# A change to a kernel

A Trainium2 kernel in raw Bass. Each change is traced through the code before it is run; then its result is given, and at the end why.

## The kernel

This version passes the check below. Parts that the changes do not touch are left out, as marked.

~~~python
import concourse.bass as bass
from concourse import mybir
from contextlib import ExitStack
# ... lines 4 to 10 stand in the diff
    N, D = x.shape
    F = W1.shape[1]
    HID = w1.shape[1]
    E = src.shape[0]
    TILES = math.ceil(N / P)
    LAST = N - (TILES - 1) * P
# ... lines 17 to 23 stand in the diff
    PAD_NODE = TILES * P - 1
    GROUP = 14
# ... lines 26 to 28 left out
    assert D == KD * P and F == P and HID == KH * P and GROUPS * GROUP == TILES and PAIRS <= P
    assert 0 < EDGES_IN_LAST <= ROW and PAD_NODE >= N
    ctx = ExitStack()
    with ctx:
        def sb(name, shape, dt=f32):
            return ctx.enter_context(nc.sbuf_tensor(name, shape, dt))
        def sem(name):
            return ctx.enter_context(nc.semaphore(name))
        table = [nc.dram_tensor(f"table{i}", [TILES * P, F], f32).ap() for i in range(2)]
# ... lines 38 to 46 stand in the diff
        rstd = sb("rstd", [P, TILES])
# ... lines 48 to 55 stand in the diff
        crow = sb("crow", [P, D])
        b1row = sb("b1row", [P, F])
        wrrow = sb("wrrow", [P, D])
        fb2row = sb("fb2row", [P, D])
        fb1col = sb("fb1col", [P, KH])
        brcol = sb("brcol", [P, 1])
# ... lines 62 to 68 stand in the diff
            if start is not None:
                at[0] = start
            n = math.prod(dims)
            words = n if dt != bf16 else n // 2
            v = arena[:, at[0]:at[0] + words]
            at[0] += words
            assert at[0] <= ARENA, at[0]
            if dt != f32:
                v = v.bitcast(dt)
            names = " ".join("abcd"[:len(dims)])
            sizes = {"abcd"[i]: dims[i] for i in range(len(dims))}
            return v if len(dims) == 1 else v.rearrange(f"p ({names}) -> p {names}", **sizes)
        oh_r = carve(2, PAIR, P, dt=bf16, start=0)
        oh_q = carve(2, PAIR, TILES, dt=bf16)
        r_of = carve(CHUNKS)
# ... lines 84 to 90 stand in the diff
        Wv = carve(KD, D)
        Wq = carve(KD, D)
        WqT = carve(KD, D)
        xn = carve(D)
        xT = carve(KD, P)
        ET = carve(KD, P)
        En = carve(KD, P)
        Gs = carve(KD, D)
        GT = carve(KD, D)
        lam = carve(KD, D)
        bvrow = carve(D)
        bqb = carve(KD, P)
        fw1 = carve(KD, HID, start=after_S)
        fw2 = carve(KH, D)
        xnD = carve(D)
        x1 = carve(D)
# ... lines 107 to 113 left out
        lower = carve(P)
        cmp_ = carve(TILES)
        gt = carve(TILES)
        eq = carve(TILES)
        colsum = carve(TILES)
        before = carve(TILES)
        selw = carve(TILES)
        zer = carve(TILES)
        accf = acc[:, :, :].rearrange("p t f -> p (t f)")
        src_rows_i = accf[:, 0:ROW].bitcast(i32)
        src_rows = accf[:, ROW:2 * ROW]
        dst_rows_i = accf[:, 2 * ROW:3 * ROW].bitcast(i32)
        dst_rows = accf[:, 3 * ROW:4 * ROW]
        HG = GROUP // 2
        STEPS = TILES // HG
        SLOTS = TILES * F // (HG * D)
# ... lines 130 to 136 stand in the diff
        statsA = sb("statsA", [P, GROUP, 6])
        mean2 = sb("mean2", [P, GROUP])
        ssq = sb("ssq", [P, GROUP])
        dif = sb("dif", [P, GROUP])
        bank = [ctx.enter_context(nc.psum_tensor(f"bank{i}", [P, 512], f32)) for i in range(8)]
        visit_sum = [bank[0], bank[1]]
        pT, pK, pE, pG = bank[2], bank[3], bank[4], bank[5]
        pY1, pY = bank[3], bank[4]
# ... lines 145 to 152 left out
        s_const = sem("constants_made")
# ... lines 154 to 168 left out
        s_sq = sem("sqrt_degrees_ready")
# ... lines 170 to 183 stand in the diff
        s_sum = [sem(f"visit_summed{i}") for i in range(2)]
        s_fl = [sem(f"visits_added{i}") for i in range(2)]
# ... lines 186 to 214 left out
        s_lTe = sem("ff_lnT_evacuated")
# ... lines 216 to 221 stand in the diff
        s_cnt = sem("selection_counts")
# ... lines 223 to 229 left out
        table_t = [t.rearrange("(t p) f -> p t f", p=P) for t in table]
        out_t = out[0:(TILES - 1) * P, :].rearrange("(t p) d -> p t d", p=P)
        SMALL_LOADS = 14
        def row(ap, n=P):
# ... lines 234 to 248 stand in the diff
            full = (PAIRS - 1) * ROW
            for rows_i, e in ((dst_rows_i, dst), (src_rows_i, src)):
                sp.dma_start(rows_i[0:PAIRS - 1, :], e[0:full].rearrange("(p e) -> p e", e=ROW)).then_inc(s_edges, 16)
                sp.dma_start(rows_i[PAIRS - 1:PAIRS, 0:EDGES_IN_LAST],
                             e[full:E].rearrange("(a e) -> a e", a=1)).then_inc(s_edges, 16)
            sp.wait_ge(s_tail_zero, 1)
            sp.dma_start(xs[0:LAST, TILES - 1, :], x[(TILES - 1) * P:N, :]).then_inc(s_xtail, 16)
            with sp.Fori(0, GROUPS - 1) as g:
                sp.dma_start(xs[:, ds(g * GROUP, GROUP), :], x_tiles[:, ds(g * GROUP, GROUP), :]).then_inc(s_x, 16)
                sp.wait_ge(s_x, g * 16 + 16)
                sp.sem_inc(s_passed_sp, 1)
            sp.dma_start(xs[:, TILES - GROUP:TILES - 1, :],
                         x_tiles[:, TILES - GROUP:TILES - 1, :]).then_inc(s_x, 16)
            with sp.Fori(0, GROUPS) as g:
                sp.wait_ge(s_scaled, g + 1)
                sp.dma_start(table_t[0][:, ds(g * GROUP, GROUP), :], acc[:, ds(g * GROUP, GROUP), :]).then_inc(s_tab1, 16)
            with sp.Fori(0, TILES) as t:
                sp.wait_ge(s_fin, t + 1)
                sp.dma_start(table_t[1][:, ds(t, 1), :], acc[:, ds(t, 1), :]).then_inc(s_tab2, 16)
# ... lines 268 to 270 left out
            sp.sem_inc(s_basew, 16)
            with sp.Fori(0, TILES) as t:
                sp.wait_ge(s_base, t + 1)
                sp.dma_start(base_t[:, ds(t, 1), :], base.rearrange("p (a d) -> p a d", a=1)).then_inc(s_basew, 16)
            sp.wait_ge(s_basew, 16 * (TILES + 1))
            sp.wait_ge(s_wd, TILES)
# ... lines 277 to 298 left out
        def _(pool):
            pool.memset(dst_rows_i[0:PAIRS, EDGES_IN_LAST:ROW], PAD_NODE).then_inc(s_pad, 1)
            pool.memset(src_rows_i[0:PAIRS, EDGES_IN_LAST:ROW], 0).then_inc(s_pad, 1)
            pool.memset(xs[:, TILES - 1, :], 0.0).then_inc(s_tail_zero, 1)
            pool.memset(ident[:, :], 0.0).then_inc(s_issue, 1)
            pool.wait_ge(s_issue, 1)
            pool.affine_select(out=ident[:, :], in_=ident[:, :], compare_op=ALU.not_equal, fill=1.0, base=0,
                               pattern=[[-1, P]], channel_multiplier=1).then_inc(s_const, 1)
            pool.iota(iota_n[:, :], [[1, P]], base=0, channel_multiplier=0,
# ... lines 308 to 328 stand in the diff
            gather_layer(1)
        @block.scalar
        def _(act):
            act.dma_start(gW1[:, :, :], W1.rearrange("(k p) f -> p k f", p=P)).then_inc(s_small, 16)
            act.dma_start(gW2[:, :], W2).then_inc(s_small, 16)
            act.dma_start(b1row[:, :], row(b1)).then_inc(s_small, 16)
            act.dma_start(crow[:, :], row(b2)).then_inc(s_small, 16)
            act.dma_start(wrrow[:, :], row(wr.rearrange("d o -> (d o)"))).then_inc(s_small, 16)
            act.dma_start(fb2row[:, :], row(fb2)).then_inc(s_small, 16)
# ... lines 338 to 344 left out
            for e in range(2):
                for b in range(PAIR // 4):
# ... lines 347 to 349 left out
                    to = (dst_of if e == 0 else src_idx)[:, 0:CHUNKS].rearrange("p (g c) -> p g c", c=PAIR)
                    act.activation(to[:, :, 4 * b:4 * b + 4], view, ACT.Copy).then_inc(s_eTe, 1)
            def tile_a(g, j, first):
# ... lines 353 to 355 left out
                act.activation(xnA[:, j % 2, :], xs[:, ds(n, 1), :].rearrange("p a d -> p (a d)"), ACT.Identity,
                               bias=nmr[:, ds(n, 1)], scale=rstd[:, ds(n, 1)]).then_inc(s_xnA, 1)
# ... lines 358 to 390 left out
            def mix(t, n):
                act.wait_ge(s_mG, t + 1)
                act.activation(xn, xs[:, ds(t, 1), :].rearrange("p a d -> p (a d)"), ACT.Identity,
                               bias=nmr[:, ds(t, 1)], scale=rstd[:, ds(t, 1)]).then_inc(s_mxn, 1)
# ... lines 395 to 415 left out
            with act.Fori(0, TILES) as t:
                act.activation(xnD, xs[:, ds(t, 1), :].rearrange("p a d -> p (a d)"), ACT.Identity,
                               bias=nmr[:, ds(t, 1)], scale=rstd[:, ds(t, 1)]).then_inc(s_dxn, 1)
# ... lines 419 to 430 left out
        def _(pe):
            pe.wait_ge(s_const, 3)
            for e in range(2):
                pe.wait_ge(s_rowsf, e + 1)
                rows = (dst_rows, src_rows)[e]
# ... lines 436 to 475 left out
            with pe.Fori(1, GROUPS) as g:
                group(g, False)
            def degrees(gg, first, last_gg):
                for par in range(2):
                    pe.wait_ge(s_oh, gg * 2 + par + 1)
                    for c in range(PAIR):
                        last = nc.tensor.matmul(pDeg[:, 0:TILES], oh_r[:, par, c, :], oh_q[:, par, c, :],
                                                start=(first and par == 0 and c == 0),
                                                stop=(last_gg and par == 1 and c == PAIR - 1))
# ... lines 485 to 487 left out
            with pe.Fori(1, PAIRS // 2 - 1) as gg:
# ... lines 489 to 514 stand in the diff
                        last = nc.tensor.matmul(pK[:, e * P:(e + 1) * P], Wk[:, k, e * P:(e + 1) * P], xT[:, k, :],
                                                start=(k == 0), stop=(k == KD - 1))
                last.then_inc(s_mK, 1)
            def mix_2(t):
                pe.wait_ge(s_mE, t + 1)
                for k in range(KD):
                    last = nc.tensor.transpose(pE[:, k * P:(k + 1) * P], ET[:, k, :], ident[:, :])
                last.then_inc(s_mET, 1)
            def mix_3(t):
                pe.wait_ge(s_mEe, t + 1)
                for k in range(KD):
                    last = nc.tensor.matmul(pG[:, k * D:(k + 1) * D], En[:, k, :], xn, start=True, stop=True)
# ... lines 527 to 540 stand in the diff
                    last = nc.tensor.transpose(pT[:, k * D + c * P:k * D + (c + 1) * P], Gs[:, c, k * P:(k + 1) * P],
# ... lines 542 to 559 left out
            last.then_inc(s_m1, 1)
# ... lines 561 to 569 stand in the diff
                pe.wait_ge(s_dxn, t + 1)
                pe.wait_ge(s_aggs, t + 1)
                nc.tensor.transpose(pT[:, 0:P], aggs, ident[:, :])
# ... lines 573 to 578 stand in the diff
                    last = nc.tensor.matmul(pY1[:, 0:D], T3[:, k + 1, :], Pmix[:, k, :], start=False,
                                            stop=(k == KD - 1))
                last.then_inc(s_y1, 1)
            def ff_2(t):
                pe.wait_ge(s_ln, t + 1)
# ... lines 584 to 589 stand in the diff
                        last = nc.tensor.matmul(pH[h // 4][:, (h % 4) * P:(h % 4 + 1) * P],
                                                fw1[:, k, h * P:(h + 1) * P], T3[:, k, :],
                                                start=(k == 0), stop=(k == KD - 1))
                last.then_inc(s_h, 1)
            def ff_3(t):
                pe.wait_ge(s_H, t + 1)
# ... lines 596 to 616 stand in the diff
                pe.wait_ge(s_sel, 4 + 4 * i)
# ... lines 618 to 623 left out
        def _(dve):
            steps = [0]
            def link(ins):
                steps[0] += 1
                ins.then_inc(s_dve, 1)
                dve.wait_ge(s_dve, steps[0])
# ... lines 630 to 639 left out
            dve.tensor_copy(rng[0:PAIRS, :], rng_i[0:PAIRS, :]).then_inc(s_rngdone, 1)
# ... lines 641 to 647 stand in the diff
                                     bank[6][0:1, (2 + h) * P:(2 + h) * P + PAIRS]))
            dve.memset(zero_r, 0.0)
            dve.memset(one_r, 1.0)
            link(dve.scalar_tensor_tensor(cnt_r, hi_r, 1.0, lo_r, ALU.add, ALU.subtract))
            link(dve.tensor_tensor_scan(vin_r, cnt_r, zero_r, 0.0, ALU.add, ALU.add))
# ... lines 653 to 667 stand in the diff
                for j in range(GROUP):
                    last = dve.bn_stats(statsA[:, j, :],
                                        xs[:, ds(g * GROUP + j, 1), :].rearrange("p a d -> p (a d)"))
# ... lines 671 to 673 left out
                dve.tensor_tensor(mean2[:, :], me, mo, ALU.add)
                dve.tensor_tensor(ssq[:, :], se, so, ALU.add)
                dve.tensor_tensor(dif[:, :], me, mo, ALU.subtract).then_inc(s_bn, 1)
                dve.wait_ge(s_bn, g * 3 + 2)
                dve.scalar_tensor_tensor(dif[:, :], dif[:, :], float(D) / 4, dif[:, :], ALU.mult, ALU.mult)\
                   .then_inc(s_bn, 1)
                dve.wait_ge(s_bn, g * 3 + 3)
                dve.tensor_tensor(ssq[:, :], ssq[:, :], dif[:, :], ALU.add).then_inc(s_mvA, 1)
                dve.wait_ge(s_sdA, g + 1)
                gs = ds(g * GROUP, GROUP)
                dve.reciprocal(rstd[:, gs], rstd[:, gs]).then_inc(s_drel[0], 1)
                dve.wait_ge(s_drel[0], g + 1)
                dve.scalar_tensor_tensor(nmr[:, gs], mean2[:, :], -0.5, rstd[:, gs],
                                         ALU.mult, ALU.mult).then_inc(s_rstd, 1)
            with dve.Fori(0, GROUPS) as g:
                stats_of_group(g)
            dve.wait_ge(s_eTe, 4)
            r_i, q_i = r_of.bitcast(i32), q_of.bitcast(i32)
            link(dve.tensor_copy(r_i, dst_of[:, :]))
            link(dve.tensor_scalar(q_i, r_i, 7, None, ALU.arith_shift_right))
            link(dve.tensor_scalar(r_i, r_i, 127, None, ALU.bitwise_and))
            link(dve.tensor_copy(q_of, q_i))
            link(dve.tensor_copy(r_of, r_i))
            dve.wait_ge(s_const, 4)
            def one_hots(gg, first):
# ... lines 699 to 709 stand in the diff
                one_hots(gg, False)
# ... lines 711 to 713 left out
            for g in range(GROUPS):
                gs = slice(g * GROUP, (g + 1) * GROUP)
                dve.tensor_tensor(acc[:, gs, :], acc[:, gs, :],
# ... lines 717 to 723 stand in the diff
            dve.wait_ge(s_tab1, 16 * GROUPS)
            for layer in range(2):
                for q in range(2):
                    dve.sem_inc(s_Su[layer][q], TILES + 1)
                    dve.sem_inc(s_S[layer][q], TILES)
# ... lines 729 to 760 stand in the diff
                dve.scalar_tensor_tensor(a, a, di, b1row[:, :], ALU.mult, ALU.add).then_inc(s_fin0, 1)
                dve.wait_ge(s_fin0, t + 1)
                dve.tensor_scalar(a, a, 0.0, di, ALU.max, ALU.mult).then_inc(s_fin, 1)
            def mix_1(t, n):
                k = [0]
                def step(ins):
                    k[0] += 1
                    ins.then_inc(s_mch, 1)
                    dve.wait_ge(s_mch, t * 5 + k[0])
                dve.wait_ge(s_mK, t + 1)
                step(dve.tensor_reduce(sm[:, 28:30], pK[:, 0:D].rearrange("p (k n) -> p k n", k=KD)[:, :, 0:n], AX.X,
                                       ALU.max))
                step(dve.tensor_tensor(sm[:, 28:30], sm[:, 28:30], sm[:, 14:16], ALU.add))
                step(dve.tensor_tensor(sm[:, 30:32], sm[:, 28:30], sm[:, 16:18], ALU.max))
                dve.tensor_tensor(sm[:, 20:22], sm[:, 16:18], sm[:, 30:32], ALU.subtract)
                step(dve.tensor_tensor(sm[:, 24:26], sm[:, 14:16], sm[:, 30:32], ALU.subtract))
                step(dve.tensor_copy(sm[:, 16:18], sm[:, 30:32]))
                dve.sem_inc(s_mb, 1)
            def mix_3(t):
                dve.wait_ge(s_mE, t + 1)
                dve.tensor_tensor(sm[:, 18:20], sm[:, 18:20], sm[:, 22:24], ALU.mult).then_inc(s_mch2, 1)
                dve.wait_ge(s_mch2, t + 1)
                dve.tensor_tensor(sm[:, 18:20], sm[:, 18:20], sm[:, 26:28], ALU.add)
                dve.wait_ge(s_mG, t + 2)
                for k in range(KD):
                    last = dve.scalar_tensor_tensor(Gs[:, k, :], Gs[:, k, :], sm[:, 22 + k:23 + k],
# ... lines 787 to 800 stand in the diff
                pair_of_layer_1(g, P)
            dve.memset(ET[:, :, LAST:P], 0.0)
            with dve.Fori(TILES - 1, TILES) as g:
                pair_of_layer_1(g, LAST)
            dve.wait_ge(s_mu, TILES)
            link(dve.reciprocal(sm[:, 18:20], sm[:, 18:20]))
            for c in range(KD):
                last = dve.tensor_scalar(Gs[:, c, :], Gs[:, c, :], sm[:, 18 + c:19 + c], None, ALU.mult)
            last.then_inc(s_m3, 1)
            dve.tensor_copy(bqb, bc(sm[:, 12:14].rearrange("p (k a) -> p k a", a=1), [P, KD, P]))
            dve.wait_ge(s_m1, 3)
            link(dve.tensor_tensor(lam, pE[:, :].rearrange("p (c d) -> p c d", c=KD),
                                   bc(bvrow.rearrange("p (a d) -> p a d", a=1), [P, KD, D]), ALU.add))
# ... lines 814 to 818 left out
            dve.sem_inc(s_m3, 1)
            dve.wait_ge(s_m2, 3)
            link(dve.reciprocal(sm[:, 34:36], sm[:, 34:36]))
            link(dve.tensor_tensor(sm[:, 34:36], sm[:, 34:36], sm[:, 8:10], ALU.mult))
            link(dve.tensor_tensor(sm[:, 36:38], sm[:, 36:38], sm[:, 34:36], ALU.mult))
            link(dve.tensor_tensor(sm[:, 36:38], sm[:, 10:12], sm[:, 36:38], ALU.subtract))
            for c in range(KD):
                last = dve.tensor_scalar(lam[:, c, :], lam[:, c, :], sm[:, 34 + c:35 + c], sm[:, 36 + c:37 + c],
                                         ALU.mult, ALU.add)
            last.then_inc(s_m3, 1)
            dve.wait_ge(s_m1, 5)
            dve.wait_ge(s_m2, 4)
# ... lines 831 to 843 stand in the diff
                    self.k += 1
                    assert self.k <= Chain.PER
                    ins.then_inc(s_dch, 1)
                    dve.wait_ge(s_dch, t * Chain.PER + self.k)
            def ff_1(t, ch):
                ch.step(t, dve.tensor_scalar(aggs, acc[:, ds(t, 1), :].rearrange("p a f -> p (a f)"), dinv[:, ds(t, 1)],
                                             None, ALU.mult))
# ... lines 851 to 856 stand in the diff
                dve.sem_inc(s_passed, 1)
                dve.bn_aggr(mv[:, :], stats[:, :]).then_inc(s_var, 1)
# ... lines 859 to 864 stand in the diff
                dve.wait_ge(s_base, t + 1)
                ch.step(t, dve.tensor_tensor_reduce(out=x1, in0=ln, in1=wrrow[:, :], scale=1.0, scalar=0.0,
# ... lines 867 to 893 stand in the diff
                ins.then_inc(s_sel, 1)
                dve.wait_ge(s_sel, n_sel[0])
            key, cand, bits, msk = (sb_i for sb_i in (
                sm[:, 52:53].bitcast(i32), sm[:, 53:54].bitcast(i32), sm[:, 54:55].bitcast(i32),
                sm[:, 55:56].bitcast(i32)))
            dve.wait_ge(s_wd, TILES)
            dve.memset(ones_m, 1.0)
            dve.memset(zer, 0.0)
            dve.tensor_scalar(sm[:, 56:57], tile_base[:, TILES - 1:TILES], 0.0, None, ALU.mult)
            link(dve.tensor_copy(lower, ident[:, :]))
            link(dve.tensor_tensor_scan(lower, ident[:, :], bc(zer[:, 0:1], [P, P]), 0.0, ALU.add, ALU.add))
            link(dve.tensor_tensor(lower, lower, ident[:, :], ALU.subtract))
            link(dve.tensor_scalar(sm[:, 57:58], lower[:, LAST:LAST + 1], 1.0, 3.0e38, ALU.subtract, ALU.mult))
            link(dve.tensor_tensor(wts[:, TILES - 1:TILES], wts[:, TILES - 1:TILES], lower[:, LAST:LAST + 1], ALU.mult))
            sel(dve.tensor_tensor(wts[:, TILES - 1:TILES], wts[:, TILES - 1:TILES], sm[:, 57:58], ALU.add))
# ... lines 909 to 949 left out
def kernel(**inputs):
# ... lines 951 to 956 left out
    for name in _INS:
        a = _np.ascontiguousarray(inputs[name])
        arrays[f"in_{name}_dram"] = a
        args.append(nc.dram_tensor(f"in_{name}_dram", a.shape, _mybir.dt.from_np(a.dtype), kind="ExternalInput").ap())
    for i, (shape, dtype) in enumerate(_OUTS):
        dt = _mybir.dt.from_np(_np.dtype(dtype))
        args.append(nc.dram_tensor(f"out_{i}_dram", shape, dt, kind="ExternalOutput").ap())
# ... lines 964 to 967 left out
~~~

## The check

Each version is built for the chip and then run in the instruction-level simulator with its race detector on. The run must end, and the outputs must be finite and agree with the reference within bounds. A version can fail by a data race, a semaphore race, a deadlock, NaN or inf, wrong values, a read of memory that it has not written, or a refusal by the build. The simulator fills memory that was never written with NaN and refuses most reads of bytes that still belong to an earlier tile.

## Change 1, to the kernel above

~~~diff
--- before.py
+++ after.py
@@ -4,7 +4,7 @@
 import math
 def gps_layer_kernel(nc, x, src, dst, W1, b1, W2, b2, W_qk, b_qk, W_v, b_v, gamma, beta, attention_mask, wr, br,
                      w1, fb1, w2, fb2, out):
-    f32, bf16, i32 = mybir.dt.float32, mybir.dt.bfloat16, mybir.dt.int32
+    f32, bf16, i32, i16 = mybir.dt.float32, mybir.dt.bfloat16, mybir.dt.int32, mybir.dt.int16
     ALU, ACT, AX = mybir.AluOpType, mybir.ActivationFunctionType, mybir.AxisListType
     ds = bass.ds
     P = 128
@@ -17,7 +17,8 @@
     KD, KH = D // P, HID // P
     HALF = 8
     PAIR = 2 * HALF
-    PAIRS = 2 * math.ceil(math.ceil(E / (PAIR * P)) / 2)
+    PAIRS = 4 * math.ceil(math.ceil(E / (PAIR * P)) / 4)
+    SETS = 4
     ROW = PAIR * P
     CHUNKS = PAIRS * PAIR
     EDGES_IN_LAST = E - (PAIRS - 1) * ROW
@@ -38,9 +39,9 @@
         base_rows = nc.dram_tensor("base_rows", [TILES * P, D], f32).ap()
         xs = sb("xs", [P, TILES, D])
         acc = sb("acc", [P, TILES, F])
-        src_idx = sb("src_idx", [P, CHUNKS + PAIR], i32)
-        dst_of = sb("dst_of", [P, CHUNKS])
-        idx_now = sb("idx_now", [P, 2, PAIR], i32)
+        src_idx = sb("src_idx", [P, CHUNKS + 2 * PAIR], i16)
+        dst_of = sb("dst_of", [P, CHUNKS], i16)
+        idx_now = sb("idx_now", [P, SETS, PAIR], i32)
         ident = sb("ident", [P, P])
         iota_n = sb("iota_n", [P, P])
         tile_base = sb("tile_base", [P, TILES])
@@ -48,8 +49,7 @@
         nmr = sb("nmr", [P, TILES])
         dinv = sb("dinv", [P, TILES])
         wts = sb("wts", [P, TILES])
-        ctl = sb("ctl", [1, PAIRS, 6], i32)
-        released = sb("released", [1, PAIRS + 1], i32)
+        ctl = sb("ctl", [1, PAIRS + 1, 4], i32)
         gW1 = sb("gW1", [P, KD, F])
         gW2 = sb("gW2", [P, D])
         Pmix = sb("Pmix", [P, KD, D])
@@ -62,7 +62,7 @@
         epscol = sb("epscol", [P, 1])
         drel = sb("drel", [P, HALF])
         sm = sb("sm", [P, 64])
-        ARENA = 10300
+        ARENA = 12000
         arena = sb("arena", [P, ARENA])
         at = [0]
         def carve(*dims, dt=f32, start=None):
@@ -84,7 +84,7 @@
         q_of = carve(CHUNKS)
         xnA = carve(2, D)
         xTA = carve(2, D)
-        ring = carve(PAIR, F, start=0)
+        ring = carve(2 * PAIR, F, start=0)
         S = carve(HALF, P)
         after_S = at[0]
         Wk = carve(KD, D)
@@ -130,7 +130,7 @@
         tail = accf.rearrange("p (s j d) -> p s j d", s=SLOTS, j=HG)
         rng = sm[:, 0:4]
         rng_i = sb("rng_i", [P, 4], i32)
-        rrow = accf[0:1, 4 * ROW:4 * ROW + 16 * PAIRS].rearrange("p (r n) -> p r n", r=8)
+        rrow = accf[0:1, 4 * ROW:4 * ROW + 20 * PAIRS].rearrange("p (r n) -> p r n", r=10)
         stats = sb("stats", [P, 6])
         stats2 = sb("stats2", [P, 2, 6])
         mv = sb("mv", [P, 2])
@@ -170,14 +170,14 @@
         s_scaled = sem("table1_tiles_ready")
         s_tab1 = sem("table1_written")
         s_ctl = sem("control_table_ready")
-        s_idx = sem("indices_ready")
+        s_idx = [sem(f"indices_ready{i}") for i in range(2)]
         s_issue = sem("gathers_issued")
         s_dve = sem("vector_chain")
         s_bn = sem("x_stats_chain")
         s_passed_sp = sem("group_waits_passed")
         s_passed = sem("waits_passed")
         s_free = [sem(f"ring_half_free{i}") for i in range(2)]
-        s_gath = [[sem(f"gathered{i}_{h}") for h in range(2)] for i in range(2)]
+        s_gath = [[sem(f"gathered{i}_{h}") for h in range(4)] for i in range(2)]
         s_drel = [sem(f"relative_dst{i}") for i in range(2)]
         s_S = [[sem(f"S_ready{i}_{q}") for q in range(2)] for i in range(2)]
         s_Su = [[sem(f"S_free{i}_{q}") for q in range(2)] for i in range(2)]
@@ -216,6 +216,7 @@
         s_h = sem("ff_hidden_ready")
         s_H = sem("ff_gelu_ready")
         s_y = sem("ff_rows_ready")
+        s_yb = sem("ff_rows_biased")
         s_base = sem("base_rows_ready")
         s_basew = sem("base_rows_written")
         s_wd = sem("weighted_rows_ready")
@@ -234,15 +235,24 @@
             return ap.rearrange("(a n) -> a n", a=1).broadcast_to([n, ap.shape[0]])
         def bc(ap, shape):
             return ap.broadcast_to(shape)
-        def read_ctl(eng, g, h):
-            lo = eng.value_load(ctl[0:1, ds(g, 1), 3 * h], min_val=0, max_val=TILES - 1)
-            hi = eng.value_load(ctl[0:1, ds(g, 1), 3 * h + 1], min_val=1, max_val=TILES)
-            v0 = eng.value_load(ctl[0:1, ds(g, 1), 3 * h + 2], min_val=0, max_val=2 * PAIRS * TILES)
-            return lo, hi, v0
-        def read_released(eng, g):
-            a = eng.value_load(released[0:1, ds(g, 1)], min_val=0, max_val=TILES - 1)
-            b = eng.value_load(released[0:1, ds(g + 1, 1)], min_val=0, max_val=TILES - 1)
-            return a, b
+        def read_control(eng, engine_type, g):
+            _, words = nc.values_load_multi_w_load_instructions(
+                ctl[0:1, ds(g, 1), 0:3].rearrange("p a c -> p (a c)"), engines=[engine_type], min_val=0,
+                max_val=(1 << 31) - 1)
+            words = [eng.snap(w) for w in words]
+            def within(value, least, most):
+                return eng.snap(nc.s_assert_within(value, least, most))
+            batches = []
+            for w in words[0:2]:
+                lo = within((w >> 16) & 0xFF, 0, TILES - 1)
+                hi = within(w >> 24, 1, TILES)
+                batches.append((lo, hi, eng.snap(w & 0xFFFF)))
+            rel = words[2]
+            t0 = within(rel & 0x7F, 0, TILES - 1)
+            f0 = eng.snap((rel >> 7) & 1)
+            t1 = within((rel >> 8) & 0x7F, 0, TILES - 1)
+            f1 = eng.snap((rel >> 15) & 1)
+            return batches, (t0, f0), (t1, f1)
         @block.sync
         def _(sp):
             sp.wait_ge(s_pad, 2)
@@ -308,21 +318,22 @@
                       allow_small_or_imprecise_dtypes=True).then_inc(s_const, 1)
             pool.iota(tile_base[:, :], [[P, TILES]], base=0, channel_multiplier=0,
                       allow_small_or_imprecise_dtypes=True).then_inc(s_const, 1)
-            pool.memset(src_idx[:, CHUNKS:CHUNKS + PAIR], 0).then_inc(s_const, 1)
+            pool.memset(src_idx[:, CHUNKS:CHUNKS + 2 * PAIR], 0).then_inc(s_const, 1)
             def gather_layer(layer):
-                with pool.Fori(0, PAIRS // 2) as gg:
-                    for par in range(2):
-                        pool.wait_ge(s_idx, gg * 2 + (layer * (PAIRS + 1) + par + 1))
+                with pool.Fori(0, PAIRS // SETS) as gg:
+                    for i in range(SETS):
+                        pool.wait_ge(s_idx[layer], gg * SETS + (i + 1))
                         pool.sem_inc(s_issue, 1)
                         for h in range(2):
-                            pool.wait_ge(s_free[layer], gg * 4 + (2 * par + h + 1))
+                            pool.wait_ge(s_free[layer], gg * (2 * SETS) + (2 * i + h + 1))
                             pool.sem_inc(s_issue, 1)
+                            quarter = 2 * (i % 2) + h
                             for k in range(HALF):
                                 c = h * HALF + k
                                 pool.indirect_dma_start(
-                                    ring[:, c, :], None, table[layer],
-                                    bass.IndirectOffsetOnAxis(ap=idx_now[:, par, c:c + 1], axis=0),
-                                ).then_inc(s_gath[layer][h], 16)
+                                    ring[:, quarter * HALF + k, :], None, table[layer],
+                                    bass.IndirectOffsetOnAxis(ap=idx_now[:, i, c:c + 1], axis=0),
+                                ).then_inc(s_gath[layer][quarter], 16)
             pool.wait_ge(s_tab1, 16 * GROUPS)
             gather_layer(0)
             pool.wait_ge(s_tab2, 16 * TILES)
@@ -489,26 +500,31 @@
                 degrees(gg, False, False)
             degrees(PAIRS // 2 - 1, False, True)
             pe.wait_ge(s_ctl, 1)
-            def visits(layer, g, h):
-                lo, hi, v0 = read_ctl(pe, g, h)
-                with pe.Fori(lo, hi) as t:
-                    v = v0 + t
-                    pe.wait_ge(s_gath[layer][h], g * (16 * HALF) + 16 * HALF)
-                    pe.wait_ge(s_fl[layer], v + 1)
-                    for k in range(HALF):
-                        q = k // 4
-                        if k % 4 == 0:
-                            pe.wait_ge(s_S[layer][q], v + 1)
-                        last = nc.tensor.matmul(visit_sum[h][:, 0:F], S[:, k, :], ring[:, h * HALF + k, :],
-                                                start=(k == 0), stop=(k == HALF - 1))
-                        if k == 3:
-                            last.then_inc(s_Su[layer][0], 1)
-                    last.then_inc(s_sum[layer], 1)
+            def visit(layer, batch, gg, quarter, t):
+                v = batch[2] + t
+                h = quarter % 2
+                pe.wait_ge(s_gath[layer][quarter], gg * (16 * HALF) + 16 * HALF)
+                pe.wait_ge(s_fl[layer], v + 1)
+                for k in range(HALF):
+                    q = k // 4
+                    if k % 4 == 0:
+                        pe.wait_ge(s_S[layer][q], v + 1)
+                    last = nc.tensor.matmul(visit_sum[h][:, 0:F], S[:, k, :], ring[:, quarter * HALF + k, :],
+                                            start=(k == 0), stop=(k == HALF - 1))
+                    if k == 3:
+                        last.then_inc(s_Su[layer][0], 1)
+                last.then_inc(s_sum[layer], 1)
+            def other_visits(layer, batch, gg, quarter):
+                lo, hi, _ = batch
+                with pe.If(hi > lo + 1):
+                    with pe.Fori(lo + 1, hi) as t:
+                        visit(layer, batch, gg, quarter, t)
             def mix_1(t):
                 pe.wait_ge(s_mxn, t + 1)
                 for k in range(KD):
                     last = nc.tensor.transpose(pT[:, k * P:(k + 1) * P], xn[:, k * P:(k + 1) * P], ident[:, :])
                 last.then_inc(s_mT, 1)
+            def mix_keys(t):
                 pe.wait_ge(s_mTe, t + 1)
                 for e in range(KD):
                     for k in range(KD):
@@ -527,14 +543,24 @@
                 last.then_inc(s_mG, 1)
             pe.wait_ge(s_mz, 16 * 4)
             pe.sem_inc(s_mG, 1)
-            def pair_of_layer_1(g):
-                mix_1(g)
-                visits(0, g, 0)
-                mix_2(g)
-                visits(0, g, 1)
-                mix_3(g)
-            with pe.Fori(0, TILES) as g:
-                pair_of_layer_1(g)
+            def pair_of_layer_1(gg, par, mixing):
+                g = gg * 2 + par
+                (b0, b1), _, _ = read_control(pe, mybir.EngineType.PE, g)
+                if mixing:
+                    mix_1(g)
+                visit(0, b0, gg, 2 * par, b0[0])
+                if mixing:
+                    mix_keys(g)
+                other_visits(0, b0, gg, 2 * par)
+                visit(0, b1, gg, 2 * par + 1, b1[0])
+                if mixing:
+                    mix_2(g)
+                other_visits(0, b1, gg, 2 * par + 1)
+                if mixing:
+                    mix_3(g)
+            with pe.Fori(0, TILES // 2) as gg:
+                for par in range(2):
+                    pair_of_layer_1(gg, par, True)
             pe.wait_ge(s_m3, 1)
             for c in range(KD):
                 for k in range(KD):
@@ -561,9 +587,9 @@
             for c in range(KD):
                 last = nc.tensor.matmul(pT[:, 0:D], bqb[:, c, :], lam[:, c, :], start=(c == 0), stop=(c == KD - 1))
             last.then_inc(s_m1, 1)
-            with pe.Fori(TILES, PAIRS) as g:
-                visits(0, g, 0)
-                visits(0, g, 1)
+            with pe.Fori(TILES // 2, PAIRS // 2) as gg:
+                for par in range(2):
+                    pair_of_layer_1(gg, par, False)
             pe.wait_ge(s_mixed, 1)
             pe.wait_ge(s_fw, 32)
             def ff_1(t):
@@ -573,6 +599,7 @@
                 for k in range(KD):
                     last = nc.tensor.transpose(pT[:, (k + 1) * P:(k + 2) * P], xnD[:, k * P:(k + 1) * P], ident[:, :])
                 last.then_inc(s_dT, 1)
+            def ff_mixed(t):
                 pe.wait_ge(s_dTe, t + 1)
                 nc.tensor.matmul(pY1[:, 0:D], T3[:, 0, :], gW2[:, :], start=True, stop=False)
                 for k in range(KD):
@@ -584,6 +611,7 @@
                 for k in range(KD):
                     last = nc.tensor.transpose(pT[:, k * P:(k + 1) * P], ln[:, k * P:(k + 1) * P], ident[:, :])
                 last.then_inc(s_lT, 1)
+            def ff_hidden(t):
                 pe.wait_ge(s_lTe, t + 1)
                 for h in range(KH):
                     for k in range(KD):
@@ -596,21 +624,32 @@
                 for h in range(KH):
                     last = nc.tensor.matmul(pY[:, 0:D], H[:, h, :], fw2[:, h, :], start=(h == 0), stop=(h == KH - 1))
                 last.then_inc(s_y, 1)
-            with pe.Fori(0, PAIRS) as g:
-                t0, t1 = read_released(pe, g)
-                with pe.If(t1 > t0):
-                    ff_1(t0)
-                visits(1, g, 0)
-                with pe.If(t1 > t0):
-                    ff_2(t0)
-                visits(1, g, 1)
-                with pe.If(t1 > t0):
-                    ff_3(t0)
-            tend, _unused = read_released(pe, PAIRS - 1) if False else (
-                pe.value_load(released[0:1, PAIRS:PAIRS + 1], min_val=0, max_val=TILES - 1), None)
+            with pe.Fori(0, PAIRS // 2) as gg:
+                for par in range(2):
+                    g = gg * 2 + par
+                    (b0, b1), (t0, f0), (t1, f1) = read_control(pe, mybir.EngineType.PE, g)
+                    with pe.If(f1 > 0):
+                        ff_3(t1)
+                    with pe.If(f0 > 0):
+                        ff_1(t0)
+                    visit(1, b0, gg, 2 * par, b0[0])
+                    with pe.If(f0 > 0):
+                        ff_mixed(t0)
+                    other_visits(1, b0, gg, 2 * par)
+                    visit(1, b1, gg, 2 * par + 1, b1[0])
+                    with pe.If(f0 > 0):
+                        ff_2(t0)
+                    other_visits(1, b1, gg, 2 * par + 1)
+                    with pe.If(f0 > 0):
+                        ff_hidden(t0)
+            _, (tend, _), (t1, f1) = read_control(pe, mybir.EngineType.PE, PAIRS)
+            with pe.If(f1 > 0):
+                ff_3(t1)
             with pe.Fori(tend, TILES) as t:
                 ff_1(t)
+                ff_mixed(t)
                 ff_2(t)
+                ff_hidden(t)
                 ff_3(t)
             pe.wait_ge(s_sel, 2)
             for i in range(32):
@@ -641,7 +680,10 @@
             dve.wait_ge(s_rngT, 1)
             lo_r, hi_r, cnt_r, zero_r, vin_r = (rrow[:, i, :] for i in range(5))
             m_r, done_r, one_r = rrow[:, 5, 0:PAIRS], rrow[:, 6, 0:PAIRS], rrow[:, 7, 0:PAIRS]
-            rel_r = rrow[:, 7, PAIRS:2 * PAIRS]
+            rel_r = rrow[:, 8, 0:PAIRS + 2]
+            flag_r = rrow[:, 9, 0:PAIRS + 2]
+            wi = ctl[:, 0:PAIRS, 0:2]
+            hi_i = rrow[:, 7, :].bitcast(i32).rearrange("p (g h) -> p g h", h=2)
             for h in range(2):
                 dve.tensor_copy(lo_r.rearrange("p (g h) -> p g h", h=2)[:, :, h], bank[6][0:1, h * P:h * P + PAIRS])
                 link(dve.tensor_copy(hi_r.rearrange("p (g h) -> p g h", h=2)[:, :, h],
@@ -653,15 +695,23 @@
             lo2 = lo_r.rearrange("p (g h) -> p g h", h=2)
             link(dve.tensor_tensor(m_r, lo2[:, :, 0], lo2[:, :, 1], ALU.min))
             link(dve.tensor_tensor_scan(done_r[:, ::-1], m_r[:, ::-1], m_r[:, ::-1], 1e9, ALU.min, ALU.min))
-            link(dve.tensor_tensor_scan(rel_r, one_r, done_r, 0.0, ALU.add, ALU.min))
-            cview = ctl[:, :, :].rearrange("p g (h c) -> p g h c", h=2)
-            dve.tensor_copy(cview[:, :, :, 0], lo2)
-            dve.tensor_scalar(cview[:, :, :, 1], hi_r.rearrange("p (g h) -> p g h", h=2), 1.0, None, ALU.add)
+            link(dve.memset(rel_r, 0.0))
+            link(dve.tensor_tensor_scan(rel_r[:, 2:PAIRS + 2], one_r, done_r, 0.0, ALU.add, ALU.min))
+            link(dve.memset(flag_r, 0.0))
+            link(dve.tensor_tensor(flag_r[:, 0:PAIRS + 1], rel_r[:, 1:PAIRS + 2], rel_r[:, 0:PAIRS + 1], ALU.subtract))
             link(dve.tensor_tensor(vin_r, vin_r, cnt_r, ALU.subtract))
-            link(dve.tensor_scalar(vin_r, vin_r, float(TILES), None, ALU.add))
-            dve.tensor_tensor(cview[:, :, :, 2], vin_r.rearrange("p (g h) -> p g h", h=2), lo2, ALU.subtract)
-            dve.memset(released[:, 0:1], 0)
-            dve.tensor_copy(released[:, 1:PAIRS + 1], rel_r).then_inc(s_ctl, 1)
+            link(dve.scalar_tensor_tensor(vin_r, vin_r, float(TILES), lo_r, ALU.add, ALU.subtract))
+            link(dve.scalar_tensor_tensor(vin_r, lo_r, 65536.0, vin_r, ALU.mult, ALU.add))
+            link(dve.tensor_copy(wi, vin_r.rearrange("p (g h) -> p g h", h=2)))
+            link(dve.tensor_scalar(hi_i, hi_r.rearrange("p (g h) -> p g h", h=2), 1.0, None, ALU.add))
+            link(dve.tensor_scalar(hi_i, hi_i, 24, None, ALU.logical_shift_left))
+            link(dve.tensor_tensor(wi, wi, hi_i, ALU.bitwise_or))
+            tmp_r = rrow[:, 0, 0:PAIRS + 2]
+            done_w = rrow[:, 1, 0:PAIRS + 1]
+            link(dve.scalar_tensor_tensor(tmp_r, flag_r, 128.0, rel_r, ALU.mult, ALU.add))
+            link(dve.scalar_tensor_tensor(done_w, tmp_r[:, 0:PAIRS + 1], 256.0, tmp_r[:, 1:PAIRS + 2], ALU.mult,
+                                          ALU.add))
+            dve.tensor_copy(ctl[:, :, 2:3].rearrange("p g a -> p (g a)"), done_w).then_inc(s_ctl, 1)
             dve.wait_ge(s_xtail, 16)
             def stats_of_group(g):
                 dve.wait_ge(s_x, g * 16 + 16)
@@ -699,11 +749,11 @@
                 for par in range(2):
                     if not first:
                         dve.wait_ge(s_ohu, gg * 2 + par - 1)
-                    for c in range(PAIR):
-                        col = ds(gg * (2 * PAIR) + (par * PAIR + c), 1)
-                        dve.tensor_scalar(oh_r[:, par, c, :], iota_n[:, :], r_of[:, col], None, ALU.is_equal)
-                        last = dve.tensor_scalar(oh_q[:, par, c, :], iota_n[:, 0:TILES], q_of[:, col], None,
-                                                 ALU.is_equal)
+                    cols = ds(gg * (2 * PAIR) + par * PAIR, PAIR)
+                    for to, of, width in ((oh_r, r_of, P), (oh_q, q_of, TILES)):
+                        last = dve.tensor_tensor(
+                            to[:, par, :, :], bc(iota_n[:, 0:width].rearrange("p (a n) -> p a n", a=1), [P, PAIR, width]),
+                            bc(of[:, cols].rearrange("p (c a) -> p c a", a=1), [P, PAIR, width]), ALU.is_equal)
                     last.then_inc(s_oh, 1)
             one_hots(0, True)
             with dve.Fori(1, PAIRS // 2) as gg:
@@ -717,7 +767,8 @@
                                   bc(dinv[:, gs].rearrange("p (t a) -> p t a", a=1), [P, GROUP, F]),
                                   ALU.mult).then_inc(s_scaled, 1)
             dve.wait_ge(s_eTe, 8)
-            dve.tensor_copy(idx_now[:, 0, :], src_idx[:, 0:PAIR]).then_inc(s_idx, 1)
+            dve.tensor_copy(idx_now[:, 0:2, :], src_idx[:, 0:2 * PAIR].rearrange("p (a c) -> p a c", a=2))\
+               .then_inc(s_idx[0], 2)
             dve.memset(sm[:, 16:18], -3.0e38)
             dve.memset(sm[:, 18:20], 0.0)
             link(dve.memset(Gs, 0.0))
@@ -729,32 +780,38 @@
                 dve.sem_inc(s_sum[layer], TILES)
                 dve.sem_inc(s_drel[layer], TILES)
                 dve.sem_inc(s_fl[layer], TILES + 1)
-                dve.sem_inc(s_free[layer], 2)
+                dve.sem_inc(s_free[layer], 4)
             GROUPS_DONE = GROUPS
-            def visits(layer, g, h):
-                lo, hi, v0 = read_ctl(dve, g, h)
+            def build(layer, batch, g, h, t):
+                v = batch[2] + t
                 done = GROUPS_DONE if layer == 0 else 0
-                with dve.Fori(lo, hi) as t:
-                    v = v0 + t
-                    dve.tensor_scalar(drel[:, :], dst_of[:, ds(g * PAIR + h * HALF, HALF)], tile_base[:, ds(t, 1)], None,
-                                      ALU.subtract).then_inc(s_drel[layer], 1)
-                    dve.wait_ge(s_drel[layer], v + (done + 1))
-                    for q in range(2):
-                        if q == 0:
-                            dve.wait_ge(s_Su[layer][0], v + 1)
-                        else:
-                            dve.wait_ge(s_fl[layer], v + 1)
-                        dve.tensor_tensor(S[:, 4 * q:4 * q + 4, :],
-                                          bc(iota_n[:, :].rearrange("p (a n) -> p a n", a=1), [P, 4, P]),
-                                          bc(drel[:, 4 * q:4 * q + 4].rearrange("p (c a) -> p c a", a=1), [P, 4, P]),
-                                          ALU.is_equal).then_inc(s_S[layer][q], 1)
-                    dve.wait_ge(s_sum[layer], v + 1)
-                    a = acc[:, ds(t, 1), :].rearrange("p a f -> p (a f)")
-                    dve.tensor_tensor(a, visit_sum[h][:, 0:F], a, ALU.add).then_inc(s_fl[layer], 1)
+                dve.tensor_scalar(drel[:, :], dst_of[:, ds(g * PAIR + h * HALF, HALF)], tile_base[:, ds(t, 1)], None,
+                                  ALU.subtract).then_inc(s_drel[layer], 1)
+                dve.wait_ge(s_drel[layer], v + (done + 1))
+                for q in range(2):
+                    if q == 0:
+                        dve.wait_ge(s_Su[layer][0], v + 1)
+                    else:
+                        dve.wait_ge(s_fl[layer], v + 1)
+                    dve.tensor_tensor(S[:, 4 * q:4 * q + 4, :],
+                                      bc(iota_n[:, :].rearrange("p (a n) -> p a n", a=1), [P, 4, P]),
+                                      bc(drel[:, 4 * q:4 * q + 4].rearrange("p (c a) -> p c a", a=1), [P, 4, P]),
+                                      ALU.is_equal).then_inc(s_S[layer][q], 1)
+            def add(layer, batch, h, t):
+                v = batch[2] + t
+                dve.wait_ge(s_sum[layer], v + 1)
+                a = acc[:, ds(t, 1), :].rearrange("p a f -> p (a f)")
+                dve.tensor_tensor(a, visit_sum[h][:, 0:F], a, ALU.add).then_inc(s_fl[layer], 1)
+            def other_visits(layer, batch, g, h):
+                lo, hi, _ = batch
+                with dve.If(hi > lo + 1):
+                    with dve.Fori(lo + 1, hi) as t:
+                        build(layer, batch, g, h, t)
+                        add(layer, batch, h, t)
                 dve.sem_inc(s_free[layer], 1)
-            def next_indices(g):
-                dve.tensor_copy(idx_now[:, ds((g + 1) % 2, 1), :].rearrange("p a c -> p (a c)"),
-                                src_idx[:, ds(g * PAIR + PAIR, PAIR)]).then_inc(s_idx, 1)
+            def next_indices(layer, g):
+                dve.tensor_copy(idx_now[:, ds((g + 2) % SETS, 1), :].rearrange("p a c -> p (a c)"),
+                                src_idx[:, ds(g * PAIR + 2 * PAIR, PAIR)]).then_inc(s_idx[layer], 1)
             def finish_layer_1(t):
                 a = acc[:, ds(t, 1), :].rearrange("p a f -> p (a f)")
                 di = dinv[:, ds(t, 1)]
@@ -787,14 +844,18 @@
                                                     pG[:, k * D:(k + 1) * D], ALU.mult, ALU.add)
                 last.then_inc(s_mu, 1)
             def pair_of_layer_1(g, n):
+                (b0, b1), (t0, f0), _ = read_control(dve, mybir.EngineType.DVE, g)
+                next_indices(0, g)
+                build(0, b0, g, 0, b0[0])
+                add(0, b0, 0, b0[0])
+                other_visits(0, b0, g, 0)
+                build(0, b1, g, 1, b1[0])
                 if n is not None:
                     mix_1(g, n)
-                next_indices(g)
-                visits(0, g, 0)
-                t0, t1 = read_released(dve, g)
-                with dve.If(t1 > t0):
+                add(0, b1, 1, b1[0])
+                other_visits(0, b1, g, 1)
+                with dve.If(f0 > 0):
                     finish_layer_1(t0)
-                visits(0, g, 1)
                 if n is not None:
                     mix_3(g)
             with dve.Fori(0, TILES - 1) as g:
@@ -831,13 +892,14 @@
             dve.tensor_tensor(crow[:, :], crow[:, :], pT[:, 0:D], ALU.add).then_inc(s_mixed, 1)
             with dve.Fori(TILES, PAIRS) as g:
                 pair_of_layer_1(g, None)
-            tend = dve.value_load(released[0:1, PAIRS:PAIRS + 1], min_val=0, max_val=TILES - 1)
+            _, (tend, _), _ = read_control(dve, mybir.EngineType.DVE, PAIRS)
             with dve.Fori(tend, TILES) as t:
                 finish_layer_1(t)
-            dve.tensor_copy(idx_now[:, 0, :], src_idx[:, 0:PAIR]).then_inc(s_idx, 1)
+            dve.tensor_copy(idx_now[:, 0:2, :], src_idx[:, 0:2 * PAIR].rearrange("p (a c) -> p a c", a=2))\
+               .then_inc(s_idx[1], 2)
             dve.wait_ge(s_tab2, 16 * TILES)
             class Chain:
-                PER = 8
+                PER = 7
                 def __init__(self):
                     self.k = 0
                 def step(self, t, ins):
@@ -851,6 +913,7 @@
                 dve.sem_inc(s_aggs, 1)
                 ch.step(t, dve.tensor_tensor(x1, xs[:, ds(t, 1), :].rearrange("p a f -> p (a f)"), crow[:, :],
                                              ALU.add))
+            def ff_norm(t, ch):
                 dve.wait_ge(s_y1, t + 1)
                 ch.step(t, dve.tensor_tensor(x1, x1, pY1[:, 0:D], ALU.add))
                 ch.step(t, dve.bn_stats(stats[:, :], x1))
@@ -859,6 +922,7 @@
                 dve.wait_ge(s_sd, t + 1)
                 ch.step(t, dve.reciprocal(sm[:, 41:42], sm[:, 40:41]))
                 dve.tensor_scalar(ln, x1, mv[:, 0:1], sm[:, 41:42], ALU.subtract, ALU.mult).then_inc(s_ln, 1)
+            def ff_route(t, ch):
                 dve.wait_ge(s_ln, t + 1)
                 dve.wait_ge(s_basew, t * 16 + 16)
                 dve.tensor_tensor(base, x1, ln, ALU.add).then_inc(s_base, 1)
@@ -867,27 +931,40 @@
                                                     op0=ALU.mult, op1=ALU.add, accum_out=sm[:, 42:43]))
                 ch.step(t, dve.tensor_tensor(sm[:, 43:44], sm[:, 42:43], brcol[:, :], ALU.add))
                 dve.tensor_copy(wts[:, ds(t, 1)], sm[:, 43:44])
-            def ff_3(t, ch):
+                assert ch.k == Chain.PER
+            def ff_3(t):
+                rows = xs[:, ds(t, 1), :].rearrange("p a f -> p (a f)")
                 dve.wait_ge(s_y, t + 1)
-                ch.step(t, dve.tensor_tensor(x1, pY[:, 0:D], fb2row[:, :], ALU.add))
-                assert ch.k == Chain.PER
-                dve.tensor_scalar(xs[:, ds(t, 1), :].rearrange("p a f -> p (a f)"), x1, sm[:, 43:44], None,
-                                  ALU.mult).then_inc(s_wd, 1)
+                dve.tensor_tensor(rows, pY[:, 0:D], fb2row[:, :], ALU.add).then_inc(s_yb, 1)
+                dve.wait_ge(s_yb, t + 1)
+                dve.tensor_scalar(rows, rows, sm[:, 43:44], None, ALU.mult).then_inc(s_wd, 1)
             with dve.Fori(0, PAIRS) as g:
-                t0, t1 = read_released(dve, g)
+                (b0, b1), (t0, f0), (t1, f1) = read_control(dve, mybir.EngineType.DVE, g)
                 ch = Chain()
-                with dve.If(t1 > t0):
+                next_indices(1, g)
+                build(1, b0, g, 0, b0[0])
+                with dve.If(f0 > 0):
                     ff_1(t0, ch)
-                next_indices(g)
-                visits(1, g, 0)
-                visits(1, g, 1)
-                with dve.If(t1 > t0):
-                    ff_3(t0, ch)
-            tend = dve.value_load(released[0:1, PAIRS:PAIRS + 1], min_val=0, max_val=TILES - 1)
+                with dve.If(f1 > 0):
+                    ff_3(t1)
+                add(1, b0, 0, b0[0])
+                other_visits(1, b0, g, 0)
+                build(1, b1, g, 1, b1[0])
+                with dve.If(f0 > 0):
+                    ff_norm(t0, ch)
+                add(1, b1, 1, b1[0])
+                other_visits(1, b1, g, 1)
+                with dve.If(f0 > 0):
+                    ff_route(t0, ch)
+            _, (tend, _), (t1, f1) = read_control(dve, mybir.EngineType.DVE, PAIRS)
+            with dve.If(f1 > 0):
+                ff_3(t1)
             with dve.Fori(tend, TILES) as t:
                 ch = Chain()
                 ff_1(t, ch)
-                ff_3(t, ch)
+                ff_norm(t, ch)
+                ff_route(t, ch)
+                ff_3(t)
             n_sel = [0]
             def sel(ins):
                 n_sel[0] += 1
~~~

### Trace

1. The hunks in order.
- `i16` is added. `PAIRS` rounds to a multiple of 4, `SETS = 4`.
- `src_idx`, `dst_of` become int16; `src_idx` gains a `PAIR` of padding; `idx_now` has 4 sets.
- `ctl` becomes `[1, PAIRS + 1, 4]`; `released` goes. `ARENA` 10300 to 12000; `ring` doubles; `rrow` has 10 rows.
- `s_idx` per layer, `s_gath` per quarter, new `s_yb`.
- `read_control` unpacks three words through a multi-load and shifts.
- Pool gathers into four ring quarters.
- PE: `visit`, `other_visits`, `mix_keys`, `ff_mixed`, `ff_hidden`; `ff_3` moves to the next pair; loops run over `TILES // 2`, `PAIRS // 2`.
- DVE: packed control words, broadcast one-hots, `s_free` seeded 4, `build`/`add`, `ff_norm`, `ff_route`, `ff_3(t)` in place on `xs`, `PER = 7`.

2. Shapes. `pG[:, k * D:(k + 1) * D]` in a 512-column bank and `sm[:, 28:30]` give KD = 2, D = 256; F = 128. The inputs are left out, so TILES and PAIRS are symbols. `TILES % 14 == 0` makes TILES even. Can the new rounding break `0 < EDGES_IN_LAST`? It does if it adds a whole pair; E is not printed. With `PAIRS <= P` and `Fori(TILES, PAIRS)`, TILES ≤ 126, so node ids stay below 16128, inside int16, and tile ids fit `0x7F`.

3. Space. Per partition: arena +6800 B; `src_idx` and `dst_of` save about 64·PAIRS B (6400 B at PAIRS = 100); `idx_now` +128 B; `ctl` 16(PAIRS+1) against 28·PAIRS+4 B. The net change is small. Inside the arena: `ring` 4096 + `S` 1024 = 5120. Mixing buffers: eleven of 512... counted: Wk, Wv, Wq, WqT 2048; xn, xT, ET, En 1024; Gs, GT, lam 1536; bvrow, bqb 512; total 5120, ending at 10240. The feed-forward carve has `fw1` 2·HID + `fw2` 2·HID; `pH[h // 4]` suggests HID = 1024, so 4096 + 512 reaches 9728, and lines 107–113 are left out. The old limit bounded the old end at 10300 and the shift is 2048, so the worst case 12348 would exceed 12000; the printed lines do not decide it.

4. Control words. `wi = lo·65536 + (vin + TILES − lo)` is below 127·65536 + 65535 < 2^24, exact in fp32. `hi_i` aliases row 7, where `one_r` lives; the scan reading `one_r` is linked earlier. `hi + 1 ≤ 126`, shifted by 24, stays positive. `rel_r[0:2] = 0`, `rel_r[j+2]` = released after pair j. Word g = `tmp[g]·256 + tmp[g+1]`, so t0 = `rel_r[g+1]`, f0 = `rel_r[g+2] − rel_r[g+1]`, and (t1, f1) is the preceding pair's (t0, f0). For g = PAIRS: `flag_r[PAIRS+1]` is the memset 0, t0 = final count, (t1, f1) is pair PAIRS−1's. `tmp_r` and `done_w` overwrite `lo_r`, `hi_r` after their linked readers. `hi_i` is an int32 output of an add followed by an int32 shift; the passing `q_i` shift shows integer in and out, and this one is also int32 to int32.

5. Who writes `ctl[0, PAIRS, 0:2]`? `wi = ctl[:, 0:PAIRS, 0:2]` covers rows 0..PAIRS−1. The last copy writes `ctl[:, :, 2:3]`, column 2 of all PAIRS+1 rows. No memset of `ctl` appears. `read_control(dve, ..., PAIRS)` loads `ctl[0:1, ds(g, 1), 0:3]`, so words 0 and 1 of row PAIRS are read though never written. They also pass through `within`: NaN fill read as int32 would likely give lo and hi outside its ranges. This read happens on every schedule, first on DVE after layer 0's last pair. The old `released` table had every entry written.

6. Index ring. Seed: sets 0,1 written, `s_idx` = 2. `next_indices(g)` writes set (g+2)%4 and raises `s_idx` to g+3. Pool pair p waits `≥ p+1`. At g = 2 set 0 is rewritten with pair 4; pair 0's gathers finished, since DVE's `add` of pair 0 waited `s_sum`, which PE raised after `s_gath`. Last: g = PAIRS−1 reads columns up to CHUNKS + 2·PAIR, the memset padding. The seed's `then_inc(..., 2)` on a compute instruction departs from the Trainium skill, "Trainium Kernel Development and Optimization", which says compute semaphores increment by 1; whether the build refuses 2 is not stated there. At layer 1's seed, sets 0,1 were last read by pairs PAIRS−4, PAIRS−3, long added.

7. Ring quarters. Batch b = 2p+h waits `s_free ≥ b+1`; seed 4 admits b = 0..3. Batch 4 needs 5, raised after batch 0's `other_visits`, same quarter 0. Pool quarter `2·(i%2)+h` matches PE's `2·par+h`. Each quarter gets 128 per use; PE at gg waits 128(gg+1). The next use of a quarter is issued only after `s_free`, so only one batch is in flight per semaphore.

8. Layer 0 ordering. PE: mix_1, visit b0, mix_keys, others, visit b1, mix_2, others, mix_3. DVE: build/add b0, others, build b1, mix_1 (needs `s_mK`, raised before visit b1), add b1, others, mix_3. PE mix_2 needs `s_mE`, which follows DVE mix_1 via `s_mb`; DVE reaches it before add b1. ACT's lines 395–415 are left out. No cycle shows. `finish_layer_1(t0)` moves later, after the adds; the last add to that tile has `s_fl` waited inside `build`.

9. Layer 1 ordering. PE `ff_3(t1)` needs only `s_H`. PE ff_1 needs `s_aggs` from DVE ff_1, which follows build b0; `s_Su`, `s_fl` there depend on the preceding pair. DVE ff_norm needs `s_y1` from `ff_mixed`, before visit b1. PE `ff_3(t)` writes `pY` (bank4); DVE `ff_3(t−1)` read it before ff_norm(t), which leads to `s_ln`, `s_H`. `sm[:, 43:44]` is read by `ff_3(t1)` before `ff_route(t0)` overwrites it, with chain waits between. Chain count: 2 + 3 + 2 = 7.

10. New unlinked neighbours. `ff_1` writes `x1` after `ff_route`'s `base = x1 + ln`, which is waited by `s_base`, and its reduce writing `x1` is a chained step. `ff_1(t0)` and `ff_3(t1)` touch different `xs` tiles. The two writes in `ff_3` are ordered by `s_yb`. The ACT read of `xs[t]` precedes through `s_dxn`, PE, `s_y`. int16 `dst_of` feeds `tensor_scalar` and `tensor_copy`; DVE converts integer operands to fp32, exact here.

11. Ranking. Possible earlier: a build refusal from the arena assert, the increment of 2, the multi-load or register pressure; none is shown by the printed lines. Certain: step 5, the load of unwritten `ctl[0, PAIRS, 0:2]` at the end of layer 0, with range assertions on the garbage. No race or deadlock was found ahead of it. The forecast is failure by a read of never-written memory.

Verdict before the run: it reads memory that it has not written, or goes out of bounds (chance of passing: 14 in 100).

### Result

The version read memory that it had not written, or went out of bounds.

~~~text
RuntimeError: Attempt to read data for sbuf tensor ctl (id: 18) accessed memory that's partially uninitialized
~~~

## Trying a fix

Step 5 found it: `read_control(dve, mybir.EngineType.DVE, PAIRS)` loads three words of the last `ctl` row, while `wi` stops before row PAIRS. Words 0 and 1 are the uninitialized part and word 2 the written one. Both need a legal batch word, lo 0 and hi 1, not plain zero.

~~~diff
--- before.py
+++ after.py
@@ -712,4 +712,5 @@
             link(dve.scalar_tensor_tensor(done_w, tmp_r[:, 0:PAIRS + 1], 256.0, tmp_r[:, 1:PAIRS + 2], ALU.mult,
                                           ALU.add))
+            link(dve.memset(ctl[:, PAIRS:PAIRS + 1, 0:2], 1 << 24))
             dve.tensor_copy(ctl[:, :, 2:3].rearrange("p g a -> p (g a)"), done_w).then_inc(s_ctl, 1)
             dve.wait_ge(s_xtail, 16)
~~~

Every word that `read_control` loads is now written before `s_ctl` rises. The value 1 << 24 is exact in fp32 and decodes to lo 0 and hi 1, so both range assertions hold. `link` keeps its semaphore count itself, and no space is added. The message came from a run, so the build accepted the arena and the increments of 2. The remaining risk is a fault in layer 1, whose reordered steps meet left-out ScalarE lines. Chance of passing: 77 in 100.

The patched version passed the check.

The run confirms that two written words in row PAIRS are enough: layer 1 and the range assertions passed too, though nothing was run on a chip. The patch cures the fault and keeps the whole change. Its `link` adds one wait on VectorE before `s_ctl` rises. The choice of 1 << 24 over plain zero follows from `within(w >> 24, 1, TILES)`. No other printed place needs mending.

## Why change 1 failed

The rule comes from the message: every byte that a load covers must have been written, whether its value is used or not. Of the printed calls with `PAIRS`, the VectorE one after layer 0's last pair runs first, since the other two follow layer 1. The passing kernel was protected because `released` was written whole, by a memset of entry 0 and a copy into 1 to PAIRS.

For a chip, the two unwritten words reach no address or loop bound, since these callers discard the batches, but they do reach the range assertions of `within`.

The trace in hindsight. Step 5 decided it, by setting the writers of `ctl` against the `0:3` load at row `PAIRS`. The first run stopped before layer 1; the patched version ran through it, so the orderings of steps 9 and 10 held in the check as well. What the fill in step 5 gives was not tested, because the run stopped at the load, before the assertions. Steps 2, 3 and 8 rested on left-out shapes or lines. The builds and the passing run settle the doubts on `EDGES_IN_LAST`, the arena assert (`ARENA = 12000` suffices), the increment of 2, the multi-load and register pressure.

To carry over. When tables are merged and one helper loads a fixed span of words per row, list the writers of every word in that span for the extra last row, including words that the caller discards, and test the helper's range assertions against the value used to fill them.
